# A change to a kernel

A Trainium2 kernel in raw Bass. Each change is traced through the code before it is run; then its result is given, and at the end why.

## The inputs

The reference program's inputs, by name, type and shape:

~~~text
x: float32 [16, 1024, 128]
adj: int32 [16, 1024, 1024]
L0_gnn_W: float32 [128, 128]
L0_gnn_a: float32 [256, 1]
L1_gnn_W: float32 [8, 128, 16]
L1_gnn_a: float32 [8, 32, 1]
L2_gnn_rel_weights: float32 [8, 128, 128]
L2_gnn_self_w: float32 [128, 128]
L2_gnn_self_b: float32 [128]
L2_gnn_ln_gamma: float32 [128]
L2_gnn_ln_beta: float32 [128]
L3_gnn_W: float32 [4, 128, 32]
~~~

## The kernel

This version passes the check below. Parts that the changes do not touch are left out, as marked.

~~~python
from contextlib import ExitStack
import concourse.bass as bass
from concourse import mybir
ALU = mybir.AluOpType
ACT = mybir.ActivationFunctionType
AX_X = mybir.AxisListType.X
BF16 = mybir.dt.bfloat16
F32 = mybir.dt.float32
P = 128
SLOPE = 0.2
EPS = 1e-5
BIG = 2.0 ** 100
# ... lines 13 to 15 left out
        self.sem, self.per_batch = sem, per_batch
    def of(self, b, k=None):
        return b * self.per_batch + (self.per_batch if k is None else k)
# ... lines 19 to 23 left out
    def __init__(self, sem, per_batch=None):
        self.sem, self.count, self.per_batch = sem, 0, per_batch
    def begin(self, b):
        if self.count and self.per_batch is None:
            self.per_batch = self.count
        assert self.count in (0, self.per_batch), (self.count, self.per_batch)
        self.b, self.count = b, 0
    def step(self):
        self.count += 1
        return self.count if self.per_batch is None else self.b * self.per_batch + self.count
def graph_stack(nc, x, adj, L0_gnn_W, L0_gnn_a, L1_gnn_W, L1_gnn_a, L2_gnn_rel_weights, L2_gnn_self_w,
                L2_gnn_self_b, L2_gnn_ln_gamma, L2_gnn_ln_beta, L3_gnn_W, out):
    NB, N, D = x.shape
    T = N // P
    H1, _, O1 = L1_gnn_W.shape
    H3, _, O3 = L3_gnn_W.shape
    HALF = N // 2
    C1 = O1 + 1
    C3 = O3 + 1
    TURNS = 2 * T - 1
    U1, U3 = H1 * T, H3 * T
    PER = 3
# ... lines 46 to 55 stand in the diff
    with ExitStack() as ctx:
        def sb(name, shape, dt=F32):
            return ctx.enter_context(nc.sbuf_tensor(name, shape, dt))
        def signal(name, per_batch):
            return Signal(ctx.enter_context(nc.semaphore(name)), per_batch)
        def sem(name):
            return ctx.enter_context(nc.semaphore(name))
        ident = sb("ident", [P, P])
        identb = sb("identb", [P, P], BF16)
        ones = sb("ones", [P, P])
        half_neg = sb("half_neg", [P, T])
        a0_row = sb("a0_row", [P, 2, D])
        a1_row = sb("a1_row", [P, H1, 2 * O1])
        w_tmp = sb("w_tmp", [P, D])
        rhs0 = sb("rhs0", [P, D + 2])
        src0 = sb("src0", [P, P])
        dst0 = sb("dst0", [P, P])
        rhs1 = sb("rhs1", [P, D + 2 * H1])
# ... lines 74 to 80 left out
        AT = sb("AT", [P, 3, T, N], BF16)
# ... lines 82 to 89 left out
        weight0 = sb("weight0", [P, P0_RING, N])
# ... lines 91 to 108 left out
        s1row = sb("s1row", [P, S_RING, N])
        s1_parts = sb("s1_parts", [SPREAD, N], BF16)
        ramp = sb("ramp", [P, R_RING, N], BF16)
        rec1 = sb("rec1", [P, T, H1])
        xfT = sb("xfT", [P, N])
        x0T = x1T = xfT
        edges = weight0[:].rearrange("p r n -> p (r n)").bitcast(BF16).rearrange(
            "p (r n) -> p r n", n=N)
# ... lines 117 to 121 left out
        s1_mid = weight0[0:H1, 2, :].bitcast(BF16)[:, 0:N]
# ... lines 123 to 129 left out
        w3 = sb("w3", [P, T * H3, C3])
        cutT = sb("cutT", [P, H3, 2, N], BF16)
        q3 = sb("q3", [P, T * H3])
        qmax3 = sb("qmax3", [P, H3])
        qcol3 = sb("qcol3", [H3, 1])
        qdiag3 = sb("qdiag3", [H3, H3])
        shift3 = sb("shift3", [P, H3])
        weight3 = sb("weight3", [P, P_RING, N])
        rec3 = sb("rec3", [P, T, H3])
        xbT = sb("xbT", [P, N])
        x2T = x3T = xbT
        x4 = yb
        squares3 = yb.rearrange("p t (h o) -> p (t h) o", h=H3)
        cutT_all = cutT[:].rearrange("p h a n -> p (h a n)")
        y2_hi = cutT_all[:, 0:T * (D + 1)].rearrange("p (t d) -> p t d", t=T)
        y2_lo = cutT_all[:, T * (D + 1):T * (3 * D + 1)].rearrange(
            "p (t k d) -> p t k d", t=T, k=2)
        self2 = cutT_all[:, 4 * N:6 * N].bitcast(F32).rearrange("p (t d) -> p t d", t=T)
        rest2 = cutT_all[:, 6 * N:8 * N].bitcast(F32).rearrange("p (t d) -> p t d", t=T)
        rest3 = rest2.rearrange("p t (h o) -> p (t h) o", h=H3)
# ... lines 150 to 156 stand in the diff
        kp = ctx.enter_context(nc.psum_tensor("kp", [P, 5, HALF], F32))
        fp_pair = fp[:, 1:3, :].rearrange("p a b -> p (a b)")
        kp_pair = kp[:, 0:2, :].rearrange("p a b -> p (a b)")
        SUM_A_BANKS = [3, 4, 3]
        def thirds(psum, g, width):
            n = len(GROUPS[g])
            return psum[:, g, 0:n * width].rearrange("p (t c) -> p t c", t=n)
        def tiles(g):
            return slice(GROUPS[g][0], GROUPS[g][-1] + 1)
        w_loaded = sem("w_loaded")
        consts_made = sem("consts_made")
        self_turned = sem("self_turned")
        weights_ready = sem("weights_ready")
        turnstile = sem("turnstile")
        a_loaded = signal("a_loaded", 16)
        x_loaded = signal("x_loaded", 16)
        a_turned = signal("a_turned", TURNS)
        at_ready = signal("at_ready", TURNS)
# ... lines 175 to 228 left out
        bvar_ready = signal("bvar_ready", 3)
        brstd_ready = signal("brstd_ready", 3)
        x3_ready = signal("x3_ready", 1)
        x3_turned = signal("x3_turned", 1)
        x3T_ready = signal("x3T_ready", 1)
        w3_made = signal("w3_made", 1)
        w3_ready = signal("w3_ready", 1)
        cuts_ready = signal("cuts_ready", 1)
        qmax_ready = signal("qmax_ready", 1)
        qmax_turned = signal("qmax_turned", 1)
        qdiag_ready = signal("qdiag_ready", 1)
        q_spread = signal("q_spread", 1)
        shift_ready = signal("shift_ready", 1)
        cut_turned = signal("cut_turned", 2 * H3)
        cutT_act = signal("cutT_act", H3)
        cutT_dve = signal("cutT_dve", H3)
        scores_made = signal("scores_made", 2 * U3)
# ... lines 246 to 252 stand in the diff
        y4_ready = signal("y4_ready", 1)
        scaled4 = signal("scaled4", 1)
        scaled2 = signal("scaled2", 1)
        affine2_ready = signal("affine2_ready", 1)
        squares_ready = signal("squares_ready", 1)
        lowest_cut = signal("lowest_cut", 1)
        y2_first = signal("y2_first", 1)
        x4_ready = signal("x4_ready", 1)
        stored = signal("stored", 16)
        dve_setup = sem("dve_setup")
        pool_front = sem("pool_front")
        pool_back = sem("pool_back")
        pool_front_last = sem("pool_front_last")
        pool_back_last = sem("pool_back_last")
        dve_front_last = sem("dve_front_last")
        dve_back_last = sem("dve_back_last")
        dve_front = sem("dve_front")
        dve_back = sem("dve_back")
        block = ctx.enter_context(nc.Block())
        def schedule(eng, section_a, section_b):
            section_b(2, 0, None, None)
            section_a(0, 0, None, None)
            section_b(0, 1, 0, None)
            section_a(1, 1, 0, None)
            section_b(1, 2, 1, 0)
            with eng.Fori(2, NB - 4, 3) as i:
                for step in range(3):
                    r = (2 + step) % 3
                    section_a(r, i + step, i + step - 1, i + step - 2)
                    section_b(r, i + step + 1, i + step, i + step - 1)
            section_a((NB - 2) % 3, NB - 2, NB - 3, NB - 4)
            section_b((NB - 2) % 3, NB - 1, NB - 2, NB - 3)
            section_a((NB - 1) % 3, NB - 1, NB - 2, NB - 3)
            section_b((NB - 1) % 3, None, NB - 1, NB - 2)
            section_a(NB % 3, None, NB - 1, NB - 2)
            section_b(NB % 3, None, None, NB - 1)
            section_a((NB + 1) % 3, None, None, NB - 1)
# ... lines 290 to 296 stand in the diff
        A_DVE = dict(finish3=2, columns2=3, columns2_low=4, residual3=6, out2=11, stats2=12, relu2=18,
                     cut3=23, cut3_low=23, lengths3=25, cuts=27, maxima3=28, shift3=30)
        B_PE = dict(turn0=0, targets0=1, sources0=2, project0=4, adjacency=6, unit0=11, finish0=16, turn1=21,
                    project1=22, sources1=23, maxima1=24, spread1=25, spread_s1=28)
        B_ACT = dict(elu=4, turn0=0, prepare0=2, norm2=7, project0=4, adjacency=6, finish0=15, norm1=20, turn1=21,
                     project1=22, sources1=23, exps1=26, cut1=28, cut1_second=30, s1_half=28, ramps=31)
        B_DVE = dict(top0=1, z0=2, finish1=3, divide1=4, elu1=5, unit0=10, finish0=16, top1=23, maxima1=24,
                     shifts1=25, sources1=25, columns1=27, cut1=29, cut1_third=31)
        B_POOL = dict(norm2=7, add0=11, norm1=17)
        def rows(dram, b):
            return dram[bass.ds(b, 1)].rearrange("b (t p) d -> p (b t) d", p=P)
        @block.sync
        def _(sp):
            loads = [
                (rhs0[:, 0:D], L0_gnn_W),
                (a0_row[:], L0_gnn_a.rearrange("(k u) o -> o k u", k=2).broadcast_to([P, 2, D])),
                (rhs1[:, 0:D].rearrange("p (h o) -> p h o", h=H1), L1_gnn_W.rearrange("h f o -> f h o")),
                (a1_row[:], L1_gnn_a.rearrange("h k o -> o h k").broadcast_to([P, H1, 2 * O1])),
# ... lines 315 to 319 left out
                (rhs3[:].rearrange("p (h o) -> p h o", h=H3), L3_gnn_W.rearrange("h f o -> f h o")),
# ... lines 321 to 323 left out
            def load_x(b):
                if x1_ready.any_before(b):
                    sp.wait_ge(x1_ready.sem, x1_ready.before(b))
                sp.sem_inc(turnstile, 1)
                sp.dma_start(x0[:], rows(x, b)).then_inc(x_loaded.sem, 16)
            def section_a(r, f, k, m):
                if m is not None:
                    sp.wait_ge(x4_ready.sem, x4_ready.of(m))
                    sp.sem_inc(turnstile, 1)
# ... lines 333 to 339 left out
        def _(pool):
            pool.memset(ones[:], 1.0).then_inc(consts_made, 1)
            pool.memset(half_neg[:], -0.5).then_inc(consts_made, 1)
            pool.wait_ge(consts_made, 2)
            pool.affine_select(out=ident[:], in_=ones[:], compare_op=ALU.is_equal, fill=0.0, base=0,
                               pattern=[[-1, P]], channel_multiplier=1).then_inc(consts_made, 1)
            front, back = Steps(pool_front), Steps(pool_back)
            front_last, back_last = Steps(pool_front_last), Steps(pool_back_last, 1)
            def rstd(step, var_ready, rstd_ready, small, b, n):
                pool.wait_ge(var_ready.sem, var_ready.of(b, n + 1))
                pool.tensor_tensor(small[:, 5, :], small[:, 4, :], half_neg[:], ALU.pow).then_inc(step.sem, 1)
                pool.wait_ge(step.sem, step.step())
                pool.tensor_tensor(small[:, 6, :], small[:, 0, :], small[:, 5, :], ALU.mult) \
                    .then_inc(rstd_ready.sem, 1)
            def add_weight0(b, jt):
                pool.wait_ge(weight0_ready.sem, weight0_ready.of(b, jt + 1))
                so_far = weight0[:, 0, :] if jt == 1 else weight0_sum
                if jt > 1:
                    pool.wait_ge(weight0_added.sem, weight0_added.of(b, jt - 1))
                pool.tensor_tensor(weight0_sum, so_far, weight0[:, jt % P0_RING, :], ALU.add) \
                    .then_inc(weight0_added.sem, 1)
# ... lines 361 to 367 stand in the diff
                    pool.wait_ge(masked_dve.sem, masked_dve.of(b - 3))
                    pool.wait_ge(masked_pool.sem, masked_pool.of(b - 3))
                pool.sem_inc(turnstile, 1)
                pool.dma_start(AT[:, third], adj[bass.ds(b, 1)].rearrange("b (t p) n -> p (b t) n", p=P)) \
                    .then_inc(a_loaded.sem, 16)
            def layer3_residual(b):
                pool.wait_ge(o3_ready.sem, o3_ready.of(b))
                pool.tensor_tensor(yb[:], yb[:], x3[:], ALU.add).then_inc(y4_ready.sem, 1)
            def layer3_normalise(b):
                pool.wait_ge(brstd_ready.sem, brstd_ready.of(b, 3))
                pool.tensor_tensor(yb[:], yb[:], bsmall[:, 5, :].unsqueeze(2).broadcast_to([P, T, D]), ALU.mult) \
                    .then_inc(scaled4.sem, 1)
                pool.wait_ge(scaled4.sem, scaled4.of(b))
                pool.tensor_tensor(x4[:], yb[:], bsmall[:, 6, :].unsqueeze(2).broadcast_to([P, T, D]), ALU.add) \
                    .then_inc(x4_ready.sem, 1)
            def layer2_affine(b):
                pool.wait_ge(normed2.sem, normed2.of(b))
                pool.tensor_tensor(yb[:], yb[:], gamma2[:].unsqueeze(1).broadcast_to([P, T, D]), ALU.mult) \
# ... lines 386 to 389 left out
            def layer3_squares(b):
                pool.wait_ge(w3_ready.sem, w3_ready.of(b))
                pool.tensor_tensor(squares3, w3[:, :, 0:O3], w3[:, :, 0:O3], ALU.mult).then_inc(squares_ready.sem, 1)
# ... lines 393 to 413 left out
            def section_b(r, n, f, k):
# ... lines 415 to 418 left out
                for s in range(B_STEPS):
# ... lines 420 to 426 left out
                    if k is not None and s - 1 in POOL_MASKS:
# ... lines 428 to 430 left out
        def _(pe):
            def turn_rows(src, dst, done):
                for t in range(T):
                    last = pe.transpose(dst[:, t * P:(t + 1) * P], src[:, t, :], ident[:])
                last.then_inc(done.sem, 1)
            def project(xT, rhs, width, dst, done):
                for g in range(len(GROUPS)):
                    for n, t in enumerate(GROUPS[g]):
# ... lines 439 to 441 left out
            def turn_adjacency(b, third, q):
# ... lines 443 to 449 left out
                for t in range(jt + row, T):
                    src = AT[:, third, jt, t * P:(t + 1) * P] if row else AT[:, third, t, jt * P:(jt + 1) * P]
                    last = pe.transpose(dst[:, t * P:(t + 1) * P], src, identb[:])
                last.then_inc(a_turned.sem, 1)
            def spread(lhsT, rhs, dst):
                for n in range(2):
                    last = pe.matmul(dst[:, n * HALF:(n + 1) * HALF], lhsT, rhs[:, n * HALF:(n + 1) * HALF],
# ... lines 457 to 472 left out
            def layer0_unit(b, jt):
# ... lines 474 to 476 left out
                for n in range(2):
                    last = pe.matmul(fp[:, 1 + n, :], h0[:, jt, :], weight0[:, jt % P0_RING, n * HALF:(n + 1) * HALF],
                                     start=(jt == 0), stop=(jt == T - 1))
                last.then_inc(weight0_used.sem, 1)
            def layer0_finish(b):
                pe.wait_ge(num0T_ready.sem, num0T_ready.of(b))
                for t in range(T):
                    last = pe.transpose(fp_pair[:, t * P:(t + 1) * P], num0T[:, t * P:(t + 1) * P], ident[:])
# ... lines 485 to 496 left out
            def layer1_sources(b):
                pe.wait_ge(h1_ready.sem, h1_ready.of(b))
                for n in range(2):
                    last = pe.matmul(fp[0:H1, 1 + n, :], rhs1[:, D:D + H1], x1T[:, n * HALF:(n + 1) * HALF],
                                     start=True, stop=True)
                last.then_inc(s1_made.sem, 1)
            def layer1_turn_maxima(b):
                pe.wait_ge(tmax1_ready.sem, tmax1_ready.of(b))
                pe.transpose(fp[0:H1, 0, 0:P], tmax1[:], ident[:]).then_inc(tmax1_turned.sem, 1)
# ... lines 506 to 509 left out
            def layer1_sum_all(b, third, t):
# ... lines 511 to 517 left out
                for jt in range(T):
                    for k in range(PARTS):
                        last = pe.matmul(kp[:, SUM_A_BANKS[t // PER], n * H1 * C1:(n + 1) * H1 * C1].rearrange(
                                             "p (h c) -> p h c", h=H1),
                                         AT[:, third, jt, t * P:(t + 1) * P], vh_parts[:, jt, :, k, 1, :],
# ... lines 523 to 525 left out
            def spread_s1(b, n):
# ... lines 527 to 532 left out
                pe.matmul(fp[:, 0, :], pick1[:, h, :], s1_parts[:, half * HALF:(half + 1) * HALF],
                          start=True, stop=True).then_inc(s1_spread.sem, 1)
            def layer1_unit(b, u):
# ... lines 536 to 541 left out
                for t in range(T):
                    col = (t % 4) * P
                    last = pe.matmul(fp[:, 1 + t // 4, col:col + 2 * PARTS * C1],
# ... lines 545 to 548 left out
            def layer2_turn(b):
                pe.wait_ge(x2_ready.sem, x2_ready.of(b))
                if sum3_ready.any_before(b):
                    pe.wait_ge(sum3_ready.sem, sum3_ready.before(b))
                turn_rows(x2, kp_pair, x2_turned)
            def layer2_project(b):
# ... lines 555 to 557 left out
                for t in range(T):
                    last = pe.matmul(kp[:, 1 + t // 2, (t % 2) * 2 * D:(t % 2 + 1) * 2 * D],
                                     x2T[:, t * P:(t + 1) * P], rhs2[:], start=True, stop=True)
                last.then_inc(y2_made.sem, 1)
            def layer2_sum(b, third, t):
                if t == 0:
                    pe.wait_ge(y2_ready.sem, y2_ready.of(b))
                g, col = t // PER, t % PER * (D + 1)
                for jt in range(T):
                    lhsT = AT[:, third, jt, t * P:(t + 1) * P]
                    pe.matmul(kp[:, g, col:col + D + 1], lhsT, y2_hi[:, jt, :], start=(jt == 0), stop=False,
                              skip_group_check=True)
                    for k in range(2):
                        last = pe.matmul(kp[:, g, col:col + D], lhsT, y2_lo[:, jt, k, :], start=False,
# ... lines 572 to 574 left out
            def layer3_turn(b):
                pe.wait_ge(x3_ready.sem, x3_ready.of(b))
                turn_rows(x3, kp_pair, x3_turned)
            def layer3_project(b):
                pe.wait_ge(x3T_ready.sem, x3T_ready.of(b))
                for t in range(T):
                    last = pe.matmul(kp[:, 3 + t // 4, (t % 4) * D:(t % 4 + 1) * D], x3T[:, t * P:(t + 1) * P],
                                     rhs3[:], start=True, stop=True)
                last.then_inc(w3_made.sem, 1)
            def layer3_turn_maxima(b):
                pe.wait_ge(qmax_ready.sem, qmax_ready.of(b))
                pe.transpose(kp[0:H3, 0, 0:P], qmax3[:], ident[:]).then_inc(qmax_turned.sem, 1)
            def layer3_spread_maxima(b):
                pe.wait_ge(qdiag_ready.sem, qdiag_ready.of(b))
                pe.matmul(kp[:, 0, P:P + H3], ones[0:H3, :], qdiag3[:], start=True, stop=True) \
                    .then_inc(q_spread.sem, 1)
            def layer3_turn_cuts(b, h):
                pe.wait_ge(cuts_ready.sem, cuts_ready.of(b))
                pe.wait_ge(lowest_cut.sem, lowest_cut.of(b))
                for which, cut in enumerate((cutA, cutB)):
                    if h >= 2:
                        copied = cutT_dve if which else cutT_act
                        pe.wait_ge(copied.sem, copied.of(b, h - 1))
                    dst = kp[:, 1 + (2 * h + which) % 4, :].bitcast(BF16)
                    rows_cut = cut.rearrange("p (t h) k o -> p t h (k o)", h=H3)
                    for t in range(T):
# ... lines 601 to 607 stand in the diff
                    pe.wait_ge(shift_ready.sem, shift_ready.of(b))
                tile = slice(jt * P, (jt + 1) * P)
                for n in range(2):
# ... lines 611 to 632 stand in the diff
                pe.sem_inc(turnstile, 1)
                for g in range(len(GROUPS)):
# ... lines 635 to 642 stand in the diff
            pe.transpose(fp[:, 0, 0:P], self_w[:], ident[:]).then_inc(self_turned, 1)
            pe.wait_ge(weights_ready, 1)
            def section_a(r, f, k, m):
                for s in range(A_STEPS):
                    if k is not None and s == A_PE["turn2"]:
                        layer2_turn(k)
                    if m is not None and s == A_PE["turn_back"]:
                        layer3_turn_back(m)
                    if k is not None and s == A_PE["project2"]:
                        layer2_project(k)
                    for t in range(T):
                        if k is not None and s == A_PE["sum2"][t]:
                            layer2_sum(k, (r + 2) % 3, t)
                    for t in range(T):
                        if f is not None and s == A_PE["sum1"][t]:
                            layer1_sum_all(f, r % 3, t)
                    if k is not None and s == A_PE["turn3"]:
                        layer3_turn(k)
                    if k is not None and s == A_PE["project3"]:
# ... lines 662 to 664 left out
                    if k is not None and A_PE["cuts"] <= s < A_PE["cuts"] + H3:
# ... lines 666 to 677 left out
            def section_b(r, n, f, k):
                third = (r + 1) % 3
                for s in range(B_STEPS):
                    if k is not None and s < U3:
                        layer3_scores(k, s)
                    if n is not None:
# ... lines 684 to 688 left out
                            layer0_sources(n)
                        if s == B_PE["project0"]:
                            layer0_project(n)
                        for q in range(TURNS):
                            if s == B_PE["adjacency"] + q // 4 and q % 4 < 2:
                                turn_adjacency(n, third, q)
                        for jt in range(0, T, 2):
                            if s == B_PE["unit0"] + jt // 2:
                                layer0_unit(n, jt)
                        if s == B_PE["finish0"]:
                            layer0_finish(n)
                        if s == B_PE["turn1"]:
                            layer1_turn(n)
                        if s == B_PE["project1"]:
                            layer1_project(n)
                        if s == B_PE["sources1"]:
                            layer1_sources(n)
                        if s == B_PE["maxima1"]:
# ... lines 707 to 714 stand in the diff
                                turn_adjacency(n, third, q)
                        for jt in range(1, T, 2):
                            if s == B_PE["unit0"] + jt // 2:
                                layer0_unit(n, jt)
                        if B_PE["spread_s1"] <= s < B_PE["spread_s1"] + HALVES_AHEAD:
                            spread_s1(n, s - B_PE["spread_s1"])
            schedule(pe, section_a, section_b)
        @block.scalar
        def _(act):
            def copy(dst, src):
                return act.activation(dst, src, ACT.Copy)
            def adjacency_back(b, third, q):
                jt, row = q // 2, q % 2
                act.wait_ge(a_turned.sem, a_turned.of(b, min(2 * jt + 2, TURNS)))
                src = fp[:, q % 3, :].bitcast(BF16)[:, (jt + row) * P:N]
                dst = AT[:, third, jt + 1:T, jt * P:(jt + 1) * P] if row else AT[:, third, jt, jt * P:N]
                if row:
                    src = src.rearrange("p (t i) -> p t i", i=P)
                copy(dst, src).then_inc(at_ready.sem, 1)
# ... lines 734 to 739 left out
            def layer0_turn(b):
                act.wait_ge(x0_turned.sem, x0_turned.of(b))
                copy(x0T[:], fp_pair).then_inc(x0T_ready.sem, 1)
# ... lines 743 to 745 left out
            def layer0_project(b):
                act.wait_ge(h0_made.sem, h0_made.of(b))
                for g in range(len(GROUPS)):
# ... lines 749 to 751 left out
                    last = copy(h0[:, tiles(g), :], src[:, :, 0:D])
                last.then_inc(h0_ready.sem, 1)
            def layer0_finish(b):
                act.wait_ge(weight0_used.sem, weight0_used.of(b))
                copy(num0T[:], fp_pair).then_inc(num0T_ready.sem, 1)
            def layer1_turn(b):
                act.wait_ge(x1_turned.sem, x1_turned.of(b))
                copy(x1T[:], fp_pair).then_inc(x1T_ready.sem, 1)
            def layer1_project(b):
                act.wait_ge(h1_made.sem, h1_made.of(b))
                for g in range(len(GROUPS)):
                    last = copy(st1[:, tiles(g), :], thirds(fp, g, D + 2 * H1)[:, :, D:D + 2 * H1])
                last.then_inc(st1_ready.sem, 1)
                for g in range(len(GROUPS)):
                    for n, t in enumerate(GROUPS[g]):
                        last = copy(h1[:, t, :, 0:O1], thirds(fp, g, D + 2 * H1)[:, n, 0:D].rearrange(
                            "p (h o) -> p h o", h=H1))
                last.then_inc(h1_ready.sem, 1)
            def layer1_sources(b):
                act.wait_ge(s1_made.sem, s1_made.of(b))
                copy(s1_parts[0:H1, :], fp_pair[0:H1, :]).then_inc(s1_first.sem, 1)
# ... lines 773 to 777 left out
            def layer1_cut(b):
                flat = "p t h a c -> p (t h) (a c)"
                act.wait_ge(vh_whole.sem, vh_whole.of(b))
                copy(vh_parts[:, :, :, 0, :, :].rearrange(flat), vh[:].rearrange(flat)).then_inc(vh_first.sem, 1)
            def layer1_cut_second(b):
                flat = "p t h a c -> p (t h) (a c)"
                act.wait_ge(vh_rested.sem, vh_rested.of(b))
                copy(vh_parts[:, :, :, 1, :, :].rearrange(flat), vh_rest[:].rearrange(flat)) \
                    .then_inc(vh_second.sem, 1)
            def layer1_sum_all(b, g):
                act.wait_ge(sumA_made.sem, sumA_made.of(b, g + 1))
                n = len(GROUPS[g])
                copy(sumA[:, tiles(g)], kp[:, SUM_A_BANKS[g], 0:n * H1 * C1].rearrange(
                         "p (t h c) -> p t h c", t=n, h=H1)) \
                    .then_inc(sumA_ready.sem, 1)
            def s1_half(b, n):
# ... lines 794 to 797 left out
                copy(s1row[:, h % S_RING, half * HALF:(half + 1) * HALF], fp[:, 0, :]).then_inc(s1_ready.sem, 1)
            def ramp_unit(b, u):
                h, jt, r = u // T, u % T, RAMPS.index(u)
                if r >= R_RING:
                    act.wait_ge(edges_ready.sem, edges_ready.of(b, RAMPS[r - R_RING] + 1))
                act.wait_ge(s1_ready.sem, s1_ready.of(b, 2 * h + 2))
                act.activation(ramp[:, r % R_RING, :], s1row[:, h % S_RING, :], ACT.Relu, bias=tbig1[:, jt, h:h + 1],
                               scale=BIG).then_inc(ramp_ready.sem, 1)
            def layer1_finish(b):
                act.wait_ge(elu_min.sem, elu_min.of(b))
                act.activation(elu, elu, ACT.Exp).then_inc(elu_exp.sem, 1)
            def layer2_turn(b):
                act.wait_ge(x2_turned.sem, x2_turned.of(b))
                copy(x2T[:], kp_pair).then_inc(x2T_ready.sem, 1)
            def layer3_turn(b):
                act.wait_ge(x3_turned.sem, x3_turned.of(b))
                copy(x3T[:], kp_pair).then_inc(x3T_ready.sem, 1)
            def layer3_project(b):
                act.wait_ge(w3_made.sem, w3_made.of(b))
                src = kp[:, 3:5, :].rearrange("p a (b o) -> p (a b) o", o=O3)
                copy(cutA[:, :, 2, :], src)
                copy(w3[:, :, 0:O3], src).then_inc(w3_ready.sem, 1)
            def layer3_turn_cuts(b, h):
# ... lines 821 to 829 stand in the diff
                    q = 2 * w + n
# ... lines 831 to 839 stand in the diff
                for s in range(A_STEPS):
                    if f is not None and s % 4 == 3 and S_RING <= (s + 5) // 4 < H1:
                        s1_half(f, 2 * ((s + 5) // 4))
                    if f is not None and s % 4 == 1 and S_RING <= (s + 3) // 4 < H1:
                        s1_half(f, 2 * ((s + 3) // 4) + 1)
                    while f is not None and ramps < len(RAMPS) and RAMPS[ramps] <= 2 * s + 3:
                        ramp_unit(f, RAMPS[ramps])
                        ramps += 1
                    for g in range(len(GROUPS)):
                        if f is not None and s == A_ACT["sum1"][g]:
                            layer1_sum_all(f, g)
                    if k is not None and s == A_ACT["turn2"]:
                        layer2_turn(k)
                    if k is not None:
                        if s == A_ACT["normed2"]:
                            normalise(brstd_ready, normed2, k, 0, yb, yb, bsmall)
                        if s == A_ACT["norm3"]:
                            normalise(brstd_ready, x3_ready, k, 1, yb, x3, bsmall)
                        if s == A_ACT["turn3"]:
                            layer3_turn(k)
                        if s == A_ACT["project3"]:
                            layer3_project(k)
                        if A_ACT["cuts"] <= s < A_ACT["cuts"] + H3:
                            layer3_turn_cuts(k, s - A_ACT["cuts"])
# ... lines 864 to 871 stand in the diff
                        layer1_finish(f)
                    if f is not None and s == B_ACT["norm2"]:
                        normalise(frstd_ready, x2_ready, f, 1, yf, x2, fsmall)
                    if n is not None:
                        if s == B_ACT["turn0"]:
                            layer0_turn(n)
                        if s == B_ACT["prepare0"]:
                            layer0_prepare(n)
                        if s == B_ACT["project0"]:
                            layer0_project(n)
                        for q in range(TURNS):
                            if s == B_ACT["adjacency"] + q // 4:
                                adjacency_back(n, third, q)
                        if s == B_ACT["finish0"]:
                            layer0_finish(n)
                        if s == B_ACT["norm1"]:
                            normalise(frstd_ready, x1_ready, n, 0, yf, x1, fsmall)
                        if s == B_ACT["turn1"]:
# ... lines 890 to 907 left out
        def _(dve):
            front, back = Steps(dve_front), Steps(dve_back)
            front_last, back_last = Steps(dve_front_last), Steps(dve_back_last, 5)
            def spread_over(col, width):
                return col.unsqueeze(len(col.shape)).broadcast_to(list(col.shape) + [width])
            def per_tile(row):
                return row.unsqueeze(1).broadcast_to([P, T, D])
            def layer_stats(chain, y, stat, small, var_ready):
# ... lines 916 to 923 left out
                dve.tensor_scalar(small[:, 0, :], small[:, 3, :], -0.5, None, ALU.mult)
                dve.scalar_tensor_tensor(out=small[:, 7, :], in0=small[:, 1, :], scalar=D / 4.0,
                                         in1=small[:, 1, :], op0=ALU.mult, op1=ALU.mult).then_inc(chain.sem, 1)
# ... lines 927 to 929 left out
                dve.tensor_scalar(small[:, 4, :], small[:, 2, :], 1.0 / D, EPS, ALU.mult, ALU.add) \
                    .then_inc(var_ready.sem, 1)
            def prepare_weights():
# ... lines 933 to 936 left out
                for k, spread_w in ((0, src0), (1, dst0)):
                    dve.tensor_tensor(w_tmp[:], rhs0[:, 0:D], a0_row[:, k, :], ALU.mult).then_inc(step.sem, 1)
# ... lines 939 to 942 left out
                for k in range(2):
                    dve.tensor_tensor(w_tmp[:].rearrange("p (h o) -> p h o", h=H1),
                                      rhs1[:, 0:D].rearrange("p (h o) -> p h o", h=H1),
                                      a1_row[:, :, k * O1:(k + 1) * O1], ALU.mult).then_inc(step.sem, 1)
# ... lines 947 to 953 left out
                for k in range(PARTS):
                    part = slice(32 * k, 32 * k + H1)
                    dve.tensor_copy(pick1[part, :, :], spread_over(ident[part, part], P))
                dve.tensor_copy(identb[:], ident[:])
                dve.memset(h1[:, :, :, O1:C1], 1.0)
                dve.memset(w3[:, :, O3:C3], 1.0)
                dve.wait_ge(self_turned, 1)
                dve.tensor_copy(rhs2[:, D:2 * D], fp[:, 0, 0:P]).then_inc(weights_ready, 1)
            def layer0_top(b):
# ... lines 963 to 965 left out
                dve.tensor_scalar(T0neg[:], T0[:], -1.0, None, ALU.mult)
                dve.tensor_scalar(T0neg2[:], T0[:], -SLOPE, None, ALU.mult).then_inc(T0_ready.sem, 1)
# ... lines 968 to 970 left out
            def layer0_unit(b, third, jt):
# ... lines 972 to 979 left out
                dve.tensor_scalar(w, c0, v0s[:, jt:jt + 1], v0[:, jt:jt + 1], ALU.mult, ALU.max) \
                    .then_inc(front.sem, 1)
                dve.wait_ge(front.sem, front.step())
                dve.tensor_tensor(w, w, AT[:, third, jt, :], ALU.mult).then_inc(weight0_ready.sem, 1)
            def layer0_finish(b):
# ... lines 985 to 988 left out
                dve.tensor_tensor(yf[:], fp_pair.rearrange("p (t d) -> p t d", t=T), spread_over(rec0[:], D),
                                  ALU.mult).then_inc(front.sem, 1)
# ... lines 991 to 996 left out
            def layer1_top(b):
# ... lines 998 to 1000 left out
                dve.tensor_scalar(tneg1[:], st1[:, :, H1:2 * H1], -1.0, None, ALU.mult)
                dve.tensor_scalar(tbig1[:], st1[:, :, H1:2 * H1], BIG, None, ALU.mult)
            def layer1_turned_maxima(b):
# ... lines 1004 to 1006 left out
                dve.tensor_scalar(tdiag1[:], ident[0:H1, 0:H1], tcol1[:], None, ALU.mult) \
# ... lines 1008 to 1017 left out
            def layer1_columns(b):
# ... lines 1019 to 1021 left out
                for k in range(2):
                    last = dve.tensor_tensor(vh[:, :, :, k, :].rearrange(flat), h1[:].rearrange(flat),
                                             spread_over(v1[:, k].rearrange("p t h -> p (t h)"), C1), ALU.mult)
# ... lines 1025 to 1043 left out
            def layer1_unit(b, third, u):
# ... lines 1045 to 1047 left out
                if u in RAMPS:
                    r = RAMPS.index(u)
                    dve.wait_ge(ramp_ready.sem, ramp_ready.of(b, r + 1))
                    dve.tensor_tensor(edges[:, u % B_RING, :], ramp[:, r % R_RING, :], AT[:, third, jt, :],
                                      ALU.min).then_inc(edges_ready.sem, 1)
                else:
                    dve.wait_ge(s1_ready.sem, s1_ready.of(b, 2 * h + 2))
                    dve.scalar_tensor_tensor(out=edges[:, u % B_RING, :], in0=s1row[:, h % S_RING, :],
                                             scalar=tneg1[:, jt, h:h + 1], in1=AT[:, third, jt, :], op0=ALU.is_gt,
                                             op1=ALU.mult).then_inc(edges_ready.sem, 1)
# ... lines 1058 to 1063 left out
            def layer1_finish(b):
# ... lines 1065 to 1071 left out
                dve.tensor_tensor(A, A, spread_over(c1[:].rearrange("p t h -> p (t h)"), C1), ALU.mult).then_inc(front_last.sem, 1)
# ... lines 1073 to 1075 left out
            def layer1_divide(b):
# ... lines 1077 to 1080 left out
                dve.tensor_tensor(o, A[:, :, 0:O1],
                                  spread_over(rec1[:].rearrange("p t h -> p (t h)"), O1), ALU.mult).then_inc(front_last.sem, 1)
# ... lines 1083 to 1095 left out
            def layer2_columns(b):
                dve.wait_ge(y2_made.sem, y2_made.of(b))
                src = kp[:, 1:5, :].rearrange("p a (n c) -> p (a n) c", n=2)
# ... lines 1099 to 1109 left out
            def layer2_out(b):
                dve.wait_ge(sum2_made.sem, sum2_made.of(b))
                for g in range(len(GROUPS)):
                    last = dve.tensor_scalar(deg2[:, tiles(g)], thirds(kp, g, D + 1)[:, :, D], 1e-6, None, ALU.max)
# ... lines 1114 to 1119 left out
                for g in range(len(GROUPS)):
                    for n, t in enumerate(GROUPS[g]):
                        last = dve.scalar_tensor_tensor(out=yb[:, t, :], in0=thirds(kp, g, D + 1)[:, n, 0:D],
                                                        scalar=deg2[:, t:t + 1], in1=self2[:, t, :], op0=ALU.mult,
# ... lines 1124 to 1136 left out
            def layer3_cut(b):
                dve.wait_ge(w3_ready.sem, w3_ready.of(b))
                W = w3[:, :, 0:O3]
# ... lines 1140 to 1142 left out
                dve.tensor_copy(cutB[:, :, 0:3, :],
                                cutA[:, :, 2, :].unsqueeze(2).broadcast_to([P, T * H3, 3, O3])) \
# ... lines 1145 to 1149 left out
            def layer3_lengths(b):
                dve.wait_ge(squares_ready.sem, squares_ready.of(b))
                dve.tensor_reduce(q3[:], squares3, AX_X, ALU.add).then_inc(back.sem, 1)
                dve.wait_ge(back.sem, back.step())
                dve.tensor_reduce(qmax3[:], q3[:].rearrange("p (t h) -> p h t", h=H3), AX_X, ALU.max) \
                    .then_inc(qmax_ready.sem, 1)
            def layer3_turned_maxima(b):
                dve.wait_ge(qmax_turned.sem, qmax_turned.of(b))
                dve.tensor_reduce(qcol3[:], kp[0:H3, 0, 0:P], AX_X, ALU.max).then_inc(back.sem, 1)
                dve.wait_ge(back.sem, back.step())
                dve.tensor_scalar(qdiag3[:], ident[0:H3, 0:H3], qcol3[:], None, ALU.mult) \
                    .then_inc(qdiag_ready.sem, 1)
            def layer3_shift(b):
                dve.wait_ge(q_spread.sem, q_spread.of(b))
                dve.tensor_scalar(shift3[:], kp[:, 0, P:P + H3], -ROOT, None, ALU.mult).then_inc(shift_ready.sem, 1)
            def layer3_turn_cuts(b, h):
                dve.wait_ge(cut_turned.sem, cut_turned.of(b, 2 * h + 2))
                dve.tensor_copy(cutT[:, h, 1, :], kp[:, 1 + (2 * h + 1) % 4, :].bitcast(BF16)) \
                    .then_inc(cutT_dve.sem, 1)
# ... lines 1169 to 1175 stand in the diff
                       for g in range(len(GROUPS))]
                for g in range(len(GROUPS)):
                    last = dve.reciprocal(rec3[:, tiles(g), :], src[g][:, :, :, O3])
                last.then_inc(back_last.sem, 1)
                dve.wait_ge(back_last.sem, back_last.step())
                for g in range(len(GROUPS)):
                    last = dve.tensor_tensor(yb[:, tiles(g), :].rearrange("p t (h o) -> p t h o", h=H3),
                                             src[g][:, :, :, 0:O3], spread_over(rec3[:, tiles(g), :], O3), ALU.mult)
                last.then_inc(o3_ready.sem, 1)
            def layer3_residual(b):
                dve.wait_ge(y4_ready.sem, y4_ready.of(b))
                layer_stats(back_last, yb, bstat, bsmall, bvar_ready)
            prepare_weights()
            def section_a(r, f, k, m):
                if m is not None:
                    back_last.begin(m)
                if k is not None:
                    back.begin(k)
                for s in range(A_STEPS):
# ... lines 1195 to 1203 left out
                    if k is not None:
# ... lines 1205 to 1220 left out
                        if A_DVE["cuts"] <= s < A_DVE["cuts"] + H3:
# ... lines 1222 to 1226 left out
            def section_b(r, n, f, k):
                third = (r + 1) % 3
# ... lines 1229 to 1232 left out
                for s in range(B_STEPS):
                    if k is not None and 1 <= s <= U3 and s - 1 in DVE_MASKS:
# ... lines 1235 to 1242 left out
                    if n is not None:
# ... lines 1244 to 1247 left out
                        for jt in range(T):
                            if s == B_DVE["unit0"] + jt // 2:
                                layer0_unit(n, third, jt)
# ... lines 1251 to 1287 left out
~~~

## The check

Each version is built for the chip and then run in the instruction-level simulator with its race detector on. The run must end, and the outputs must be finite and agree with the reference within bounds. A version can fail by a data race, a semaphore race, a deadlock, NaN or inf, wrong values, a read of memory that it has not written, or a refusal by the build. The simulator fills memory that was never written with NaN and refuses most reads of bytes that still belong to an earlier tile.

## Change 1, to the kernel above

~~~diff
--- before.py
+++ after.py
@@ -46,10 +46,15 @@
     GROUPS = [range(g, min(g + PER, T)) for g in range(0, T, PER)]
     ROOT = float(O3) ** -0.5
     B_RING, P_RING, P0_RING, R_RING, S_RING = 6, 4, 3, 5, 3
-    PV_LAG = 3
+    PV_LAG = 4
     SPREAD = 96
     nc.disable_value_cache = True
     RAMPS = [u for u in range(U1) if u % 4]
+    PAIR_UNITS = U3 // 2
+    def head_tile(w):
+        return 2 * (w // (2 * T)) + w % 2, w // 2 % T
+    def side(h):
+        return slice(64 * (h % 2), 64 * (h % 2) + C3)
     POOL_MASKS = [w for w in range(U3) if w % 4 == 3]
     DVE_MASKS = [w for w in range(U3) if w not in POOL_MASKS]
     assert D == P and H1 * O1 == D and H3 * O3 == D and N == 1024 and (NB - 4) % 3 == 0
@@ -150,7 +155,7 @@
         ring3 = weight3[:].rearrange("p r n -> p (r n)").bitcast(BF16).rearrange(
             "p (w t k o) -> p w t k o", w=2, t=T * H3, k=4)
         cutA, cutB = ring3[:, 0], ring3[:, 1]
-        o3T = cutT[0:C3].rearrange("p h a n -> p (h a n)").bitcast(F32)
+        o3T = cutT[:].rearrange("p h a n -> p (h a n)").bitcast(F32)
         bstat = sb("bstat", [P, T, 6])
         bsmall = sb("bsmall", [P, 8, T])
         fp = ctx.enter_context(nc.psum_tensor("fp", [P, 3, HALF], F32))
@@ -246,7 +251,7 @@
         exp3_ready = signal("exp3_ready", 2 * U3)
         masked_dve = signal("masked_dve", U3 - len(POOL_MASKS))
         masked_pool = signal("masked_pool", len(POOL_MASKS))
-        weight3_used = signal("weight3_used", U3)
+        weight3_used = signal("weight3_used", PAIR_UNITS)
         sum3_ready = signal("sum3_ready", H3)
         sum3_turned = signal("sum3_turned", 1)
         o3_ready = signal("o3_ready", 1)
@@ -290,7 +295,7 @@
         HALVES_AHEAD = 2 * S_RING
         RAMPS_AHEAD = R_RING
         A_STEPS = U1 // 2 + 1
-        B_STEPS = U3 + PV_LAG + 1
+        B_STEPS = U3 + PV_LAG
         A_PE = dict(turn2=0, turn_back=0, project2=3, sum2=[6, 6, 7, 8, 9, 9, 9, 10],
                     sum1=[11, 13, 13, 13, 14, 15, 17, 17], turn3=21, project3=22, cuts=27, maxima3=28, shift3=29)
         A_ACT = dict(turn2=0, normed2=15, sum1=[15, 17, 19], norm3=20, turn3=21, project3=22, cuts=27)
@@ -361,7 +366,7 @@
             def layer3_mask(b, third, w):
                 pool.wait_ge(exp3_ready.sem, exp3_ready.of(b, 2 * w + 2))
                 tile = weight3[:, w % P_RING, :]
-                pool.tensor_tensor(tile, tile, AT[:, third, w % T, :], ALU.mult).then_inc(masked_pool.sem, 1)
+                pool.tensor_tensor(tile, tile, AT[:, third, head_tile(w)[1], :], ALU.mult).then_inc(masked_pool.sem, 1)
             def load_adjacency(b, third):
                 if not isinstance(b, int) or b >= 3:
                     pool.wait_ge(sum2_made.sem, sum2_made.of(b - 3))
@@ -601,7 +606,7 @@
                         last = pe.transpose(dst[:, t * P:(t + 1) * P], rows_cut[:, t, h, :], identb[:])
                     last.then_inc(cut_turned.sem, 1)
             def layer3_scores(b, w):
-                h, jt = w // T, w % T
+                h, jt = head_tile(w)
                 if w == 0:
                     pe.wait_ge(cutT_act.sem, cutT_act.of(b))
                     pe.wait_ge(cutT_dve.sem, cutT_dve.of(b))
@@ -611,22 +616,27 @@
                     q = 2 * w + n
                     if q >= 3:
                         pe.wait_ge(exp3_ready.sem, exp3_ready.of(b, q - 2))
-                    cols = slice(n * HALF, (n + 1) * HALF)
-                    pe.matmul(kp[:, 2 + q % 3, :], cutT[:, h, 1, tile], cutT[:, h, 0, cols], start=True, stop=False)
-                    pe.matmul(kp[:, 2 + q % 3, :], cutT[0:2 * O3, h, 0, tile], cutT[0:2 * O3, h, 1, cols],
+                    pe.matmul(kp[:, 2 + q % 3, :], cutT[:, h, 1, tile], cutT[:, h, 0, n * HALF:(n + 1) * HALF],
+                              start=True, stop=False)
+                for n in range(2):
+                    q = 2 * w + n
+                    pe.matmul(kp[:, 2 + q % 3, :], cutT[0:2 * O3, h, 0, tile],
+                              cutT[0:2 * O3, h, 1, n * HALF:(n + 1) * HALF],
                               start=False, stop=True).then_inc(scores_made.sem, 1)
-            def layer3_values(b, w):
-                h, jt = w // T, w % T
-                if w in POOL_MASKS:
-                    pe.wait_ge(masked_pool.sem, masked_pool.of(b, POOL_MASKS.index(w) + 1))
-                else:
-                    pe.wait_ge(masked_dve.sem, masked_dve.of(b, DVE_MASKS.index(w) + 1))
-                if jt == 0 and h:
-                    pe.wait_ge(sum3_ready.sem, sum3_ready.of(b, h))
+            def layer3_values(b, v):
+                pair, jt = v // T, v % T
+                for w in (2 * v, 2 * v + 1):
+                    if w in POOL_MASKS:
+                        pe.wait_ge(masked_pool.sem, masked_pool.of(b, POOL_MASKS.index(w) + 1))
+                    else:
+                        pe.wait_ge(masked_dve.sem, masked_dve.of(b, DVE_MASKS.index(w) + 1))
+                if jt == 0 and pair:
+                    pe.wait_ge(sum3_ready.sem, sum3_ready.of(b, 2 * pair))
                 for n in range(2):
-                    last = pe.matmul(kp[0:C3, n, :], w3[:, jt * H3 + h, :],
-                                     weight3[:, w % P_RING, n * HALF:(n + 1) * HALF],
-                                     start=(jt == 0), stop=(jt == T - 1))
+                    for h in (2 * pair, 2 * pair + 1):
+                        last = pe.matmul(kp[side(h), n, :], w3[:, jt * H3 + h, :],
+                                         weight3[:, (2 * v + h % 2) % P_RING, n * HALF:(n + 1) * HALF],
+                                         start=(jt == 0), stop=(jt == T - 1))
                 last.then_inc(weight3_used.sem, 1)
             def layer3_turn_back(b):
                 pe.wait_ge(sum3_ready.sem, sum3_ready.of(b))
@@ -635,8 +645,9 @@
                     for n, t in enumerate(GROUPS[g]):
                         for h in range(H3):
                             col = (n * H3 + h) * C3
-                            last = pe.transpose(kp[:, 2 + g, col:col + C3], o3T[:, h * N + t * P:h * N + (t + 1) * P],
-                                                ident[0:C3, 0:C3])
+                            last = pe.transpose(kp[:, 2 + g, col:col + C3],
+                                                o3T[side(h), h * N + t * P:h * N + (t + 1) * P],
+                                                ident[side(h), side(h)])
                 last.then_inc(sum3_turned.sem, 1)
             pe.wait_ge(w_loaded, 160)
             pe.wait_ge(consts_made, 3)
@@ -707,8 +718,8 @@
                             layer1_turn_maxima(n)
                         if s == B_PE["spread1"]:
                             layer1_spread_maxima(n)
-                    if k is not None and PV_LAG <= s < U3 + PV_LAG:
-                        layer3_values(k, s - PV_LAG)
+                    if k is not None and PV_LAG <= s and s % 2 == 0:
+                        layer3_values(k, (s - PV_LAG) // 2)
                     if n is not None:
                         for q in range(TURNS):
                             if s == B_PE["adjacency"] + q // 4 and q % 4 >= 2:
@@ -821,9 +832,9 @@
                 act.wait_ge(cut_turned.sem, cut_turned.of(b, 2 * h + 1))
                 copy(cutT[:, h, 0, :], kp[:, 1 + (2 * h) % 4, :].bitcast(BF16)).then_inc(cutT_act.sem, 1)
             def layer3_exp(b, w):
-                h = w // T
+                h, _ = head_tile(w)
                 if w >= P_RING:
-                    act.wait_ge(weight3_used.sem, weight3_used.of(b, w - P_RING + 1))
+                    act.wait_ge(weight3_used.sem, weight3_used.of(b, (w - P_RING) // 2 + 1))
                 if w == 0:
                     act.wait_ge(shift_ready.sem, shift_ready.of(b))
                 for n in range(2):
@@ -831,9 +842,10 @@
                     act.wait_ge(scores_made.sem, scores_made.of(b, q + 1))
                     act.activation(weight3[:, w % P_RING, n * HALF:(n + 1) * HALF], kp[:, 2 + q % 3, :], ACT.Exp,
                                    bias=shift3[:, h:h + 1], scale=ROOT).then_inc(exp3_ready.sem, 1)
-            def layer3_head_out(b, h):
-                act.wait_ge(weight3_used.sem, weight3_used.of(b, (h + 1) * T))
-                copy(o3T[:, h * N:(h + 1) * N], kp_pair[0:C3, :]).then_inc(sum3_ready.sem, 1)
+            def layer3_pair_out(b, pair):
+                act.wait_ge(weight3_used.sem, weight3_used.of(b, (pair + 1) * T))
+                for h in (2 * pair, 2 * pair + 1):
+                    copy(o3T[side(h), h * N:(h + 1) * N], kp_pair[side(h), :]).then_inc(sum3_ready.sem, 1)
             act.wait_ge(weights_ready, 1)
             def section_a(r, f, k, m):
                 ramps = RAMPS_AHEAD
@@ -864,8 +876,8 @@
             def section_b(r, n, f, k):
                 third = (r + 1) % 3
                 for s in range(B_STEPS):
-                    if k is not None and s >= T and (s - PV_LAG) % T == 0:
-                        layer3_head_out(k, (s - PV_LAG) // T - 1)
+                    if k is not None and s in (2 * T + PV_LAG - 1, U3 + PV_LAG - 1):
+                        layer3_pair_out(k, s // (2 * T) - 1)
                     if k is not None and s < U3:
                         layer3_exp(k, s)
                     if f is not None and s == B_ACT["elu"]:
@@ -1169,7 +1181,7 @@
             def layer3_mask(b, third, w):
                 dve.wait_ge(exp3_ready.sem, exp3_ready.of(b, 2 * w + 2))
                 tile = weight3[:, w % P_RING, :]
-                dve.tensor_tensor(tile, tile, AT[:, third, w % T, :], ALU.mult).then_inc(masked_dve.sem, 1)
+                dve.tensor_tensor(tile, tile, AT[:, third, head_tile(w)[1], :], ALU.mult).then_inc(masked_dve.sem, 1)
             def layer3_finish(b):
                 dve.wait_ge(sum3_turned.sem, sum3_turned.of(b))
                 src = [thirds(kp[:, 2:5], g, H3 * C3).rearrange("p t (h c) -> p t h c", h=H3)
~~~

### Trace

1. Hunks in order.
 - PV_LAG becomes 4, with new `PAIR_UNITS`, `head_tile` and `side`.
 - `o3T` spans all partitions of `cutT`.
 - `weight3_used` has period 16.
 - B_STEPS loses its +1.
 - The Pool mask takes its AT tile from `head_tile`.
 - Scores issue two first matmuls, then two second ones, in banks kp 2..4.
 - Values run per pair into kp banks 0 and 1 at `side(h)`.
 - `turn_back` reads `o3T[side(h)]` and `ident[side(h), side(h)]`, writing kp banks 2..4.
 - Values run on even steps.
 - exp takes its head from `head_tile` and has a new ring wait.
 - `layer3_pair_out` replaces `layer3_head_out` and moves to steps 19 and 35.
 - The DVE mask takes its AT tile from `head_tile`.

2. Shapes. N=1024 and T=8. `cutT[0:2 * O3]` with four parts over 128 partitions gives O3=32, H3=4, C3=33, U3=32, PAIR_UNITS=16. B_STEPS is 36, as before (32+3+1). `side` gives partitions 0:33 and 64:97.

3. Indices. `head_tile`: w=0 gives (0,0), w=1 (1,0), w=15 (1,7), w=16 (2,0), w=31 (3,7). Value unit v uses w=2v and 2v+1, heads 2·pair and 2·pair+1, tile v%8. Its slot `(2 * v + h % 2) % P_RING` equals w%4. Exp, masks and values therefore name the same head, tile and slot.

4. Trips of the value loop. s=4 gives v=0, s=18 v=7, s=20 v=8, s=34 v=15, so all 16 run before s=36. Each increments `weight3_used` once, matching period 16. Pair-out at s=19 has index 0 and waits for 8; at s=35 it has index 1 and waits for 16. Each gives two `sum3_ready` increments, four in all, matching H3.

5. Can a ring slot be overwritten early? exp w=4 and w=5 both wait for `weight3_used` 1, which is v=0, the reader of slots 0 and 1. w=18 waits for 8 (v=7, w=14,15, slots 2 and 3). w=31 waits for 14 (v=13, w=26,27). The slot is free each time.

6. Scores. For w=4, q=8 waits for 6 exps and q=9 for 7. Bank 2+8%3=4 was last used by q=5, whose exp is the sixth; bank 2 by q=6, the seventh. Hoisting the q=9 wait before the second matmul of q=8 needs only exps through 6, whose scores were issued at w≤3. No cycle. The two groups sit in different banks.

7. Does the new exp wait close a cycle? exp w=s, for even s, now waits on a value unit issued at PE step s. Before it, PE runs scores(s), needing exps through 2s-2 (w=s-1), and the first-part work of that step.
 - Step 8 adjacency q=8,9 reuses fp slots of q=5,6, copied at ACT step 7.
 - Step 12 `layer0_unit` jt=2 needs DVE step 11.
 - `finish0`=16 needs ACT `finish0`=15.
 - `project1`=22 needs ACT `turn1`=21.
 - `maxima1`=24 needs DVE `top1`=23.
 
 Each is an earlier step. v=8 at PE step 20 waits for `sum3_ready` 2 from ACT step 19, which waits only for v=7 of PE step 18. Lines 684 to 688 are not printed, but steps 2 and 4 rest on work at steps 0 to 2. Masks 2v and 2v+1 come at steps up to 2v+2, before PE step 2v+4. No deadlock in the printed lines.

8. Value matmuls. K=128, M=33, output at partition 0 or 64, so the column tiles differ. With `start`, the zero region is ⌈33/32⌉·32=64 partitions: 0-63 and 64-127. The Trainium skill's PSUM page says groups in different quadrants of one bank are independent, and different column tiles may share a bank. So the interleaved groups keep their sums. Whether the group check objects is not shown.

9. `o3T` bytes. Head h occupies 4096 bytes per partition, exactly `cutT[:, h]`. Pair 0 overwrites heads 0 and 1 after `weight3_used` 8; all scores with w<16 precede v=7 in PE's in-order matmul stream, and scores 19 onward read heads 2 and 3. Partitions 33..63 are neither copied nor read. The next writer, `layer2_columns`, waits for `y2_made`, issued on PE after `turn_back`. This closes.

10. PSUM reuse at partitions 64..96. Banks 0 and 1 are read by the shift (`shift_ready` waited at w=0) and by the cut copies (`cutT_act`, `cutT_dve`). Pair 1 waits for `sum3_ready` 2, after both ACT copies. `layer2_turn` waits for `sum3_ready.before(b)`. Ordered.

11. `turn_back` operands. For h=1 the input is `o3T[64:97]` and the identity `ident[64:97, 64:97]`, which is a true 33×33 identity. Both start at partition 64, a legal row position, and K=33 needs the 64-row tile at 64. Columns reach 3·4·33=396, under 512.

12. Is the order of these transposes enough? The inner loop runs h=0,1,2,3 with `last = pe.transpose(kp[:, 2 + g, col:col + C3], ...`. Even heads use row tile 0, odd heads row tile 64. Output is all 128 partitions of one bank, 33 fp32 columns each, with no wait between. The old code read `o3T` at partitions 0..32 for every head, so one row tile served them all.

13. The TensorE page says matmuls on distinct row groups overlap, starting about 4 ns apart; in-order completion does not separate their writes. The PSUM page says different row tiles must not access one bank at once, that software must synchronise them, and that doing so in one bank × quadrant raised a collision at four or more columns. Here h=0 and h=1 both write bank 2, all four quadrants, 33 columns. The only increment is `last.then_inc(sum3_turned.sem, 1)` after every transpose. Nothing printed separates them. Column offsets 0 and 33 are disjoint, but that does not help, as the conflict is by bank.

14. The remaining masks only change the AT tile to `head_tile(w)[1]`, in 0..7. The ACT copies at partition 64 keep input and output on the same partitions.

15. Indices, ring, counters and values close. The one open fault is the pair of row tiles writing one bank in `layer3_turn_back`, present in every batch. The forecast is a PSUM bank conflict between unsynchronised TensorE writes. The doubt is whether the simulator's detector models overlap of row tiles; if it treats the PE stream as serial, the version passes.

Verdict before the run: it fails with a data race (chance of passing: 45 in 100).

### Result

The version failed with a data race.

~~~text
PsumBankConflict: PSUM bank conflict (core 0): PE WRITE(kp) and the earlier PE WRITE(kp) both use PSUM bank 5, partitions 0-31, and nothing orders them: the earlier instruction is PE instruction #2346 and engine PE is only synchronized with PE instructions through #2337. PSUM collision: two Tensor Engine matmuls from different row tiles (stationary operands at SBUF partitions 0 and 64, tiling mode 64x128) write the same PSUM bank quadrant (partitions 0-127 and 0-127) without ordering. The PE array runs different row tiles of one tiling mode concurrently; on trn2 this is NRT error 1004 (PSUM_COLLISION) at 4 or more fp32 columns per matmul and silently wrong sums at 1-2 columns.
Prior Instruction I-4050 :  PE Matmult out=[dt.float32@kp_set+1024:[[2560, 128], [1, 33]]] in=[dt.float32@ident_set:[[128, 33], [1, 33]], dt.float32@cutT_set:[[4096, 33], [1, 128]]] start_tensor_calc=True stop_tensor_calc=True is_transpose=True tile_size=(64, 128) tile_position=(0, 0) 
Current Instruction I-4051 :  PE Matmult out=[dt.float32@kp_set+1057:[[2560, 128], [1, 33]]] in=[dt.float32@ident_set+8256:[[128, 33], [1, 33]], dt.float32@cutT_set+263168:[[4096, 33], [1, 128]]] start_tensor_calc=True stop_tensor_calc=True is_transpose=True tile_size=(64, 128) tile_position=(64, 0) 
~~~

## Trying a fix

Steps 12 and 13 found this fault. I-4050 (`h=0`) and I-4051 (`h=1`) are their two transposes: stationary operands at partitions 0 and 64, mode 64x128, columns 0 and 33 of `kp` bank 2, reported as bank 5. A repair must separate the row tiles; one wait between parity passes does.

~~~diff
--- before.py
+++ after.py
@@ -254,5 +254,5 @@
         weight3_used = signal("weight3_used", PAIR_UNITS)
         sum3_ready = signal("sum3_ready", H3)
-        sum3_turned = signal("sum3_turned", 1)
+        sum3_turned = signal("sum3_turned", 2)
         o3_ready = signal("o3_ready", 1)
         y4_ready = signal("y4_ready", 1)
@@ -642,12 +642,15 @@
                 pe.wait_ge(sum3_ready.sem, sum3_ready.of(b))
                 pe.sem_inc(turnstile, 1)
-                for g in range(len(GROUPS)):
-                    for n, t in enumerate(GROUPS[g]):
-                        for h in range(H3):
-                            col = (n * H3 + h) * C3
-                            last = pe.transpose(kp[:, 2 + g, col:col + C3],
-                                                o3T[side(h), h * N + t * P:h * N + (t + 1) * P],
-                                                ident[side(h), side(h)])
-                last.then_inc(sum3_turned.sem, 1)
+                for odd in range(2):
+                    if odd:
+                        pe.wait_ge(sum3_turned.sem, sum3_turned.of(b, 1))
+                    for g in range(len(GROUPS)):
+                        for n, t in enumerate(GROUPS[g]):
+                            for h in range(odd, H3, 2):
+                                col = (n * H3 + h) * C3
+                                last = pe.transpose(kp[:, 2 + g, col:col + C3],
+                                                    o3T[side(h), h * N + t * P:h * N + (t + 1) * P],
+                                                    ident[side(h), side(h)])
+                    last.then_inc(sum3_turned.sem, 1)
             pe.wait_ge(w_loaded, 160)
             pe.wait_ge(consts_made, 3)
~~~

All transposes of heads 0 and 2 complete before heads 1 and 3 start, so one row tile at a time writes banks 2 to 4. The count becomes two per batch; `layer3_finish` uses `of(b)`, which then waits for both. PE waits only for its own earlier work, so no cycle arises. Columns and operands stay the same. The remaining risk is a left-out wait or a fault that the conflict hid, which weighs modestly. Chance of passing: 85 in 100.

The patched version passed the check.

The pass confirms that one completion wait between the even and the odd heads removes the conflict; the patched version was not run on a chip. The patch cures the fault: head pairs and `side(h)` stay. It gives up any overlap of the two row tiles, also between different banks. `layer3_finish` still waits for all the transposes, because `sum3_turned` now has a period of 2. The printed code shows no other place to mend.

## Why change 1 failed

The deciding rule is the Trainium skill's, on its PSUM page, and the message repeats it: different row tiles may not write one bank at once, and software must synchronise them. Before the change, `o3T = cutT[0:C3]` and `ident[0:C3, 0:C3]` kept every head in one row tile. A chip would be harmed: the page measured error 1004 at four or more columns, and here there are 33.

The trace in hindsight. Steps 12 and 13 decided it and hold. One detail of step 10 is false: the copies behind `cutT_dve` read kp banks 2 and 4 (`1 + (2 * h + 1) % 4`), so of the cut copies only those behind `cutT_act` read bank 1, and none reads bank 0. The order that step 10 finds still holds. The result settles the doubt in step 15: the detector does model overlap of row tiles. Step 8's doubt about the group check is settled too, since the patched version keeps those value matmuls and passed. Step 7 rested partly on left-out lines (among them 684 to 688, and the waits behind `project1`), and step 9 on the hidden body of `layer2_columns`; the patched version leaves these places as they were and passed.

To carry over. When a change moves some matmul or transpose operands to another start partition, compare the row tiles of TensorE instructions of one tiling mode that write the same PSUM bank quadrant, and look for a completion wait or an explicit drain between different row tiles even at disjoint columns.
